# A change to a kernel

A Trainium2 kernel in raw Bass. Each change is traced through the code before it is run; then its result is given, and at the end why.

## The inputs

The reference program's inputs, by name, type and shape:

~~~text
x: float32 [32, 128, 128]
cond_1024: float32 [32, 128]
L0_cond_W_z: float32 [128, 128]
L0_cond_U_z: float32 [128, 128]
L0_cond_C_z: float32 [128, 128]
L0_cond_b_z: float32 [128]
L0_cond_W_r: float32 [128, 128]
L0_cond_U_r: float32 [128, 128]
L0_cond_C_r: float32 [128, 128]
L0_cond_b_r: float32 [128]
L0_cond_W: float32 [128, 128]
L0_cond_U: float32 [128, 128]
L0_cond_C: float32 [128, 128]
L0_cond_b: float32 [128]
L0_attn_W_in: float32 [128, 648]
L0_attn_conv_w: float32 [384, 16]
L0_attn_conv_b: float32 [384]
L0_attn_dt_bias: float32 [8]
L0_attn_A_log: float32 [8]
L0_attn_D: float32 [8]
L0_attn_init_states: float32 [8, 32, 64]
L0_attn_norm_w: float32 [256]
L0_attn_W_out: float32 [256, 128]
L0_attn_W_nl: float32 [128, 128]
L0_attn_b_nl: float32 [128]
L0_cond2_WQ_w: float32 [128, 1024]
L0_cond2_WQ_b: float32 [1024]
L0_cond2_WK_w: float32 [128, 1024]
L0_cond2_WK_b: float32 [1024]
L0_cond2_WV_w: float32 [128, 1024]
L0_cond2_WV_b: float32 [1024]
L0_cond2_WO_w: float32 [1024, 128]
L0_cond2_WO_b: float32 [128]
L0_ffn_router_kernel_DE: float32 [128, 8]
L0_ffn_kernel_gating_EDF: float32 [8, 128, 256]
L0_ffn_kernel_up_EDF: float32 [8, 128, 256]
L0_ffn_kernel_down_EFD: float32 [8, 256, 128]
L1_cond_Wx: float32 [128, 512]
L1_cond_Wh: float32 [128, 512]
L1_cond_b: float32 [512]
L1_attn_wq: float32 [128, 128]
L1_attn_bq: float32 [128]
L1_attn_wk: float32 [128, 128]
L1_attn_bk: float32 [128]
L1_attn_wv: float32 [128, 128]
L1_attn_bv: float32 [128]
L1_attn_wo: float32 [128, 128]
L1_attn_bo: float32 [128]
L1_attn_rel_bias: float32 [32, 16]
L1_cond2_Wx: float32 [128, 512]
L1_cond2_Wh: float32 [128, 512]
L1_cond2_b: float32 [512]
L1_ffn_sw1: float32 [128, 256]
L1_ffn_sw2: float32 [128, 256]
L1_ffn_sw3: float32 [256, 128]
L1_ffn_ew1: float32 [8, 128, 256]
L1_ffn_ew2: float32 [8, 128, 256]
L1_ffn_ew3: float32 [8, 256, 128]
L1_ffn_rw: float32 [128, 8]
L1_ffn_rb: float32 [8]
~~~

## The kernel

This version passes the check below. Parts that the changes do not touch are left out, as marked.

~~~python
import concourse.bass as bass
from concourse import mybir
from contextlib import ExitStack
from itertools import chain
import struct
F32 = mybir.dt.float32
F32R = mybir.dt.float32r
BF16 = mybir.dt.bfloat16
ALU = mybir.AluOpType
ACT = mybir.ActivationFunctionType
AX = mybir.AxisListType
NB, T, D = 32, 128, 128
# ... lines 13 to 21 left out
    def inc(self, name, *key, by=1):
        self.value[name] = self.value.get(name, 0) + by
        if self.counting:
            self.place[(name, *key)] = self.value[name]
        return self.sem(name), by
    def dma(self, name, *key):
        return self.inc(name, *key, by=16)
    def at(self, name, *key):
        if self.counting:
            return self.sem(name), 1
        return self.sem(name), self.place[(name, *key)]
# ... lines 33 to 65 left out
def act(e, out, in_, func, bias=0.0, scale=1.0):
    return e.activation(out, in_, func, bias=bias, scale=scale)
def stt(e, out, a, s, b, op0, op1):
    return e.scalar_tensor_tensor(out=out, in0=a, scalar=s, in1=b, op0=op0, op1=op1)
# ... lines 70 to 98 left out
        for engine in (k.tensor, k.scalar, k.vector, k.gpsimd, k.sync):
# ... lines 100 to 107 left out
class Kernel:
    def __init__(self, nc, ctx, I, out):
        self.nc, self.ctx, self.I, self.out = nc, ctx, I, out
        self.sig = Signals(nc, ctx)
        self.at, self.inc, self.dma = self.sig.at, self.sig.inc, self.sig.dma
# ... lines 113 to 115 left out
        self.bank = [ctx.enter_context(nc.psum_tensor(f"B{i}", [128, 512], F32)) for i in range(8)]
        with nc.sbuf_tensor("spare", [128, 3072], F32) as self.spare:
# ... lines 118 to 135 left out
    def area(self, base, shape, dt=F32):
# ... lines 137 to 140 left out
        t, at = base
# ... lines 142 to 148 left out
        elif len(shape) == 4:
# ... lines 150 to 211 left out
        at, inc, then = self.at, self.inc, self.then
# ... lines 213 to 221 left out
        inc, then = self.inc, self.then
# ... lines 223 to 241 left out
        I, dma = self.I, self.dma
# ... lines 243 to 255 left out
        at, inc = self.at, self.inc
# ... lines 257 to 269 left out
        at, inc = self.at, self.inc
# ... lines 271 to 279 left out
        at, inc = self.at, self.inc
# ... lines 281 to 307 left out
        at = self.at
# ... lines 309 to 312 left out
        for P, w, bank in zip(self.gru_parts(g, odd), (1, 2, 0), "RRZ"):
# ... lines 314 to 318 left out
        at, inc, gw = self.at, self.inc, self.gw
# ... lines 320 to 328 left out
        for _ in self.gru_inputs_pe(e, 0, 0):
# ... lines 330 to 357 left out
        for _ in range(n):
# ... lines 359 to 366 left out
    def gru_act(self, e):
        at, inc, th = self.at, self.inc, self.gth
        e.wait_ge(*at("gru.cond"))
        for g in range(3):
            act(e, self.gV[:, g, :], self.bank[6][:, g * 32:g * 32 + 32], ACT.Identity,
                bias=self.gb[:, g:g + 1]).then_inc(*inc("gru.V", g))
# ... lines 373 to 384 left out
    def gru_dve(self, e):
        at, inc, gw, gb, th = self.at, self.inc, self.gw, self.gb, self.gth
# ... lines 387 to 396 left out
        for t in range(T):
# ... lines 398 to 400 left out
            stt(e, self.grh[:], th[:, 1, :], 1.0, hp, ALU.add, ALU.mult).then_inc(*inc("gru.rh", t))
            e.wait_ge(*at("gru.tz", t))
            stt(e, self.gq[:], th[:, 0, :], -1.0, hp, ALU.add, ALU.mult).then_inc(*inc("gru.q", t))
            e.wait_ge(*at("gru.hh", t))
            stt(e, self.gzh[:], th[:, 0, :], 1.0, self.ghh[:], ALU.add, ALU.mult).then_inc(*inc("gru.k", t))
# ... lines 406 to 408 left out
            stt(e, hn, self.gq[:], -0.5, self.gzh[:], ALU.mult, ALU.add).then_inc(*inc("gru.h", t))
            yield
    def gru_pool(self, e):
        at, inc = self.at, self.inc
# ... lines 413 to 419 left out
    def lay_mamba(self):
# ... lines 421 to 436 left out
        ar = lambda *s, dt=F32: self.area(w, list(s), dt)
# ... lines 438 to 444 left out
        for wk in range(2):
# ... lines 446 to 449 left out
            self.mw.append(m)
    def mprep_load(self, e):
        I = self.I
# ... lines 453 to 460 left out
        for c in range(2):
            pairs.append((self.nw[:, c:c + 1], col(I["L0_attn_norm_w"][c * 128:c * 128 + 128])))
            for j in range(4):
                pairs.append((self.dcol[32 * j:32 * j + 32, c:c + 1],
                              bc(I["L0_attn_D"][4 * c + j:4 * c + j + 1], 0, 32)))
        for c in range(3):
            pairs.append((self.cb[:, c:c + 1], col(I["L0_attn_conv_b"][c * 128:c * 128 + 128])))
# ... lines 468 to 470 left out
        for _ in range(T - 6):
# ... lines 472 to 477 left out
        for _ in range(14):
# ... lines 479 to 481 left out
        for _ in range(T - 20):
# ... lines 483 to 486 left out
        at, inc = self.at, self.inc
        for _ in range(8):
# ... lines 489 to 507 left out
        at, B = self.at, self.bank[0]
# ... lines 509 to 515 left out
        for _ in range(12):
# ... lines 517 to 522 left out
        at = self.at
        e.wait_ge(*at("mdt.dve", "e"))
        act(e, self.q1, self.q1, ACT.Exp).then_inc(*self.inc("mdt.act", "e"))
        for _ in range(12):
# ... lines 527 to 530 left out
    def mdt_dve(self, e):
        at, then = self.at, self.then
# ... lines 533 to 535 left out
        then(e, e.tensor_tensor(x, P, bc(self.dtb[:], 1, NB), ALU.add), "mdt.dve", "x")
        stt(e, ex, x, -1.0, x, ALU.mult, ALU.min).then_inc(*self.inc("mdt.dve", "e"))
        yield
        e.wait_ge(*at("mdt.act", "e"))
        then(e, ts(e, z, ex, 2.0, ALU.add), "mdt.dve", "z2")
# ... lines 541 to 544 left out
        then(e, ts(e, q, ex, 1 / 19, ALU.mult, 1 / 17, ALU.add), "mdt.dve", "q")
        for k in (15, 13, 11, 9, 7, 5, 3, 1):
            then(e, e.tensor_tensor(q, q, ex, ALU.mult), "mdt.dve", "qm", k)
            then(e, ts(e, q, q, 1.0 / k, ALU.add), "mdt.dve", "qa", k)
# ... lines 549 to 551 left out
        then(e, e.tensor_tensor(x, x, q, ALU.add), "mdt.dve", "dt")
# ... lines 553 to 557 left out
        at, inc = self.at, self.inc
# ... lines 559 to 582 left out
    def conv_act(self, e):
        at, inc = self.at, self.inc
        BI, BT = self.bank[6], self.bank[7]
        def taps_out(n):
# ... lines 587 to 590 left out
            act(e, self.cvb[u % 4][:, c, :], BT[:], ACT.Identity, bias=self.cb[:, c:c + 1]).then_inc(*inc("conv.b", n))
# ... lines 592 to 616 left out
        for _ in range(4):
            yield
        tanh(n - 1)
    def conv_dve(self, e):
        at, inc = self.at, self.inc
        def silu(n):
# ... lines 623 to 625 left out
            if c < 2:
                stt(e, cv[:, c, :], th, 1.0, cv[:, c, :], ALU.add, ALU.mult).then_inc(*inc("conv.silu", n))
            else:
                if u >= 3:
                    e.wait_ge(*at(f"mw{(u - 3) % 2}.pe", "y", (u - 3) // 2 * 4 + 3))
                stt(e, C0[0:64, :], th[64:128, :], 1.0, cv[64:128, c, :], ALU.add, ALU.mult).then_inc(*inc("conv.silu", "C"))
                stt(e, cv[0:64, c, :], th[0:64, :], 1.0, cv[0:64, c, :], ALU.add, ALU.mult).then_inc(*inc("conv.silu", n))
        for _ in range(4):
            yield
        n = 0
        for u in range(8):
            for c in range(3):
# ... lines 638 to 642 left out
                for k in range(NT, 16):
                    if k > NT:
                        e.wait_ge(*at("conv.acc", n, k - 1))
                    stt(e, acc, X[:, :, 1 + k:129 + k], self.cw[:, c, k:k + 1], acc, ALU.mult, ALU.add).then_inc(
# ... lines 647 to 660 left out
        for _ in range(MAMBA_UNIT_TURNS[wk][i]):
            yield
    def mamba_pe(self, e, wk):
        at, inc = self.at, self.inc
        m, pe, dve, a = self.mw[wk], f"mw{wk}.pe", f"mw{wk}.dve", f"mw{wk}.act"
        B0, B1, B2 = self.bank[3 * wk:3 * wk + 3]
# ... lines 667 to 691 left out
        for _ in range(MAMBA_DT_TURNS):
# ... lines 693 to 701 left out
        for i in range(4):
# ... lines 703 to 709 left out
            for j in range(4):
# ... lines 711 to 718 left out
                elif i:
# ... lines 720 to 737 left out
            for h in range(2):
# ... lines 739 to 741 left out
                elif n < 15:
# ... lines 743 to 764 left out
        at, inc = self.at, self.inc
        m, pe, dve, me = self.mw[wk], f"mw{wk}.pe", f"mw{wk}.dve", f"mw{wk}.act"
        B0, B1, B2 = self.bank[3 * wk:3 * wk + 3]
# ... lines 768 to 792 left out
        for _ in range(MAMBA_DT_TURNS):
# ... lines 794 to 844 left out
    def mamba_dve(self, e, wk):
        at, inc, then = self.at, self.inc, self.then
        m, pe, me, a = self.mw[wk], f"mw{wk}.pe", f"mw{wk}.dve", f"mw{wk}.act"
        B0, B1, B2 = self.bank[3 * wk:3 * wk + 3]
        def gate(n):
            z = m["z"][n % 2]
            e.wait_ge(*at(a, "z", n))
            stt(e, z, z, 1.0, B1[:, 0:256], ALU.add, ALU.mult).then_inc(*inc(me, "zz", n))
        for _ in range(MAMBA_DT_TURNS + 4):
# ... lines 854 to 857 left out
        for i in range(4):
# ... lines 859 to 863 left out
            for j in range(4):
                n = 4 * i + j
                b, E = ub[j], m["E"][n % 2]
                if j:
                    gate(n)
                e.wait_ge(*at(pe, "bc", n))
                e.tensor_tensor(m["cbm"][:], B2[:, 256:384], self.triq[:], ALU.mult).then_inc(*inc(me, "cbm", n))
                if n:
                    e.wait_ge(*at(pe, "y", n - 1))
                e.tensor_tensor(m["xdt"][:].rearrange("p (h q) -> p h q", h=8),
                                B2[:, 0:256].rearrange("p (h q) -> p h q", h=8), bc(self.dth[:, b, :], 2, 32),
                                ALU.mult).then_inc(*inc(me, "xdt", n))
                e.wait_ge(*at(a, "ex", n, 1))
                e.wait_ge(*at(me, "cbm", n))
                e.tensor_tensor(E, E, bc(m["cbm"][:], 1, 8), ALU.mult).then_inc(*inc(me, "e", n))
                for _ in range(3):
                    yield
                y = m["y4"][:, j, :]
                e.wait_ge(*at(pe, "y", n))
                e.wait_ge(*at("mdt.act", "c"))
                if j == 0 and i:
                    e.wait_ge(*at(pe, "tr", i - 1, 1))
                then(e, e.tensor_tensor(y.rearrange("p (h q) -> p h q", h=8),
                                        B0[:, 256:512].rearrange("p (h q) -> p h q", h=8), bc(self.ec[:, b, :], 2, 32),
                                        ALU.mult), me, "yh", n)
                then(e, e.tensor_tensor(y, y, B0[:, 0:256], ALU.add), me, "y", n)
                e.tensor_tensor(y, y, m["z"][n % 2], ALU.mult).then_inc(*inc(me, "yz", n))
                yield
            if n < 15:
                gate(n + 1)
            e.wait_ge(*at(a, "ss", n))
            then(e, ts(e, m["ss"][:], m["ss"][:], 1 / 256, ALU.mult, 4e-5, ALU.add), me, "sm", i)
            e.reciprocal(m["ss"][:], m["ss"][:]).then_inc(*inc(me, "sr", i))
            yield
            e.wait_ge(*at(a, "sr", i))
            for j in range(4):
                ts(e, m["y4"][:, j, :], m["y4"][:, j, :], m["ss"][:, j:j + 1], ALU.mult).then_inc(*inc(me, "n", i, j))
            yield
            yield
            yield
            e.wait_ge(*at(a, "sq", i))
            then(e, ts(e, m["tm"][:], m["tm"][:], 1.0, ALU.add), me, "t1", i)
            e.reciprocal(m["tm"][:], m["tm"][:]).then_inc(*inc(me, "tr", i))
            yield
            yield
            e.wait_ge(*at(a, "ts", i))
            e.tensor_tensor(m["tm"][:], m["tm"][:], B0[:], ALU.mult).then_inc(*inc(me, "t", i))
            yield
            e.wait_ge(*at(pe, "nl", i))
            stt(e, flat(self.X, ub), B1[:], self.bnl[:], flat(self.X, ub), ALU.add, ALU.add).then_inc(*inc(me, "X", i))
            yield
    def mamba_pool(self, e, wk):
        for i in range(4):
            ub = UNITS[wk + 2 * i]
            e.wait_ge(*self.at(f"mw{wk}.dve", "X", i))
            e.tensor_tensor(flat(self.X, ub), flat(self.X, ub), flat(self.G, ub), ALU.add).then_inc(
                *self.inc(f"mw{wk}.pool", "X", i))
            if (wk, i) == (0, 3):
                self.cprep_pool(e)
            yield
    def lay_cond2(self):
        sb = self.sb
        self.ckc = sb("ckc", [128, 2, 8])
        self.bo = sb("cbo", [128, 1])
        self.bv = sb("cbv", [128, 8])
        ca = [self.catt, 0]
        ar = lambda *s, dt=F32: self.area(ca, list(s), dt)
        self.WQ, self.WK, self.WO = ar(128, 8, 128), ar(128, 8, 128), ar(128, 8, 128)
        self.Gak = ar(128, NB, 16)
        self.cak = ar(128, NB, 16)
        self.avo = ar(16, NB, 128)
        self.a0 = [ar(16, 512) for _ in range(2)]
        w = [self.work, 7680]
        self.WV = self.area(w, [128, 8, 128])
        self.akb = self.area(w, [128, 8, 2, 32])
        self.avb = self.area(w, [128, 8, 2, 32])
        self.wqT = self.area(w, [128, 8, 128])
        self.bqb = self.area(w, [128, 8, 128])
        self.avt = self.area(w, [64, 8, 128])
        self.wqk = [[self.hr[2 * i + h] for h in range(2)] for i in range(2)]
        w = [self.work, 0]
# ... lines 945 to 951 stand in the diff
    def cond2_biases_load(self, e):
        I = self.I
        e.dma_start(self.bo[:], col(I["L0_cond2_WO_b"])).then_inc(*self.dma("ld.cb"))
        for c in range(8):
            for d, n in ((self.ckc[:, 0, :], "L0_cond2_WQ_b"), (self.ckc[:, 1, :], "L0_cond2_WK_b"),
                         (self.bv, "L0_cond2_WV_b")):
                e.dma_start(d[:, c:c + 1], col(I[n][c * 128:c * 128 + 128])).then_inc(*self.dma("ld.cb"))
    def mamba_end(self, e):
        for wk in range(2):
            e.wait_ge(*self.at(f"mw{wk}.pool", "X", 3))
    def mamba_first_end(self, e):
        e.wait_ge(*self.at("mw0.pool", "X", 3))
        e.wait_ge(*self.at("conv.silu", 23))
    def cprep_load(self, e, queue):
        W = lambda n: self.I[n].rearrange("k (c m) -> k c m", c=8)
        self.mamba_first_end(e)
        if queue == "scalar":
            e.dma_start(self.WK, W("L0_cond2_WK_w")).then_inc(*self.dma("ld.cw1"))
            e.dma_start(self.WQ, W("L0_cond2_WQ_w")).then_inc(*self.dma("ld.cw3"))
        else:
            e.dma_start(self.WV, W("L0_cond2_WV_w")).then_inc(*self.dma("ld.cw2"))
            e.dma_start(self.WO, self.I["L0_cond2_WO_w"].rearrange("(c p) n -> p c n", p=128)).then_inc(
                *self.dma("ld.cw4"))
    def cprep_sp(self, e):
        self.cprep_load(e, "sync")
        e.wait_ge(*self.at("cprep.act", "av", 1))
        self.mamba_end(e)
        for c in range(8):
            for i in range(2):
                e.dma_start(self.avo[2 * c + i:2 * c + i + 1, :, :], self.avt[32 * i:32 * i + 32, c, :]).then_inc(
                    *self.dma("cprep.avo"))
    def cprep_pool(self, e):
        self.mamba_first_end(e)
        for x in (self.akb, self.avb):
            e.memset(x, 0.0).then_inc(*self.inc("cprep.pool"))
    def cprep_pe(self, e):
        at, inc, bank = self.at, self.inc, self.bank
        yield
        self.mamba_first_end(e)
        e.wait_ge(*at("ld.cw1"))
        e.wait_ge(*at("ld.cw2"))
        for c in range(8):
            mm(e, bank[0][:, c * 32:c * 32 + 32], self.WK[:, c, :], self.condT[:], True, True)
            last = mm(e, bank[0][:, 256 + c * 32:288 + c * 32], self.WV[:, c, :], self.condT[:], True, True)
        last.then_inc(*inc("cprep.pe", "akv"))
        e.wait_ge(*at("ld.cw3"))
        for g in range(2):
            for i in range(4):
                last = e.transpose(bank[6 + g][:, i * 128:i * 128 + 128], self.WQ[:, 4 * g + i, :], self.ident[:])
            last.then_inc(*inc("cprep.pe", "wq", g))
        yield
        yield
        e.wait_ge(*at("cprep.dve", "akv"))
        e.wait_ge(*at("ld.cw4"))
        for g in range(2):
            for i in range(4):
                c = 4 * g + i
                last = mm(e, bank[1 + g][0:64, i * 128:i * 128 + 128], self.avb[:, c].rearrange("p i b -> p (i b)"),
                          self.WO[:, c, :], True, True)
            last.then_inc(*inc("cprep.pe", "av", g))
        yield
        yield
        e.wait_ge(*at("cprep.act", "wq", 1))
        for c in range(8):
            last = mm(e, bank[0][:, c * 64:c * 64 + 64], self.wqT[:, c, :], self.akb[:, c].rearrange("p i b -> p (i b)"),
                      True, True)
        last.then_inc(*inc("cprep.pe", "Gak"))
        e.wait_ge(*at("cprep.dve", "bqb"))
        e.wait_ge(*at("cprep.act", "av", 0))
        for c in range(8):
            last = mm(e, bank[1][:, c * 64:c * 64 + 64], self.bqb[:, c, :], self.akb[:, c].rearrange("p i b -> p (i b)"),
                      True, True)
        last.then_inc(*inc("cprep.pe", "cak"))
        yield
    def cprep_act(self, e):
        at, inc = self.at, self.inc
        self.cprep_load(e, "scalar")
        yield
        yield
        for g in range(2):
            e.wait_ge(*at("cprep.pe", "wq", g))
            act(e, self.wqT[:, 4 * g:4 * g + 4, :].rearrange("p c m -> p (c m)"), self.bank[6 + g][:], ACT.Copy).then_inc(
                *inc("cprep.act", "wq", g))
        yield
        def split(i):
            for h in range(2):
                act(e, self.wqk[i][h][0][:], (self.WQ, self.WK)[i][:, 4 * h:4 * h + 4, :].rearrange("p c m -> p (c m)"),
                    ACT.Copy).then_inc(*inc("cprep.act", "w", i, h))
        split(0)
        yield
        for g in range(2):
            e.wait_ge(*at("cprep.pe", "av", g))
            act(e, self.avt[:, 4 * g:4 * g + 4, :].rearrange("p c m -> p (c m)"), self.bank[1 + g][0:64, :],
                ACT.Copy).then_inc(*inc("cprep.act", "av", g))
        yield
        split(1)
        yield
    def cprep_end_act(self, e):
        self.mamba_end(e)
        for B, x, name in ((self.bank[0], self.Gak, "Gak"), (self.bank[1], self.cak, "cak")):
            e.wait_ge(*self.at("cprep.pe", name))
            act(e, x.rearrange("p b (c i) -> p c i b", c=8), B[:].rearrange("p (c i b) -> p c i b", c=8, i=2),
                ACT.Copy).then_inc(*self.inc("cprep.act", name))
    def cprep_dve(self, e):
        at, inc = self.at, self.inc
        yield
        yield
        e.wait_ge(*at("cprep.pe", "akv"))
        e.wait_ge(*at("ld.cb"))
        e.wait_ge(*at("cprep.pool"))
        for i in range(2):
            r = slice(64 * i, 64 * i + 64)
            for d, o, b in ((self.akb, 0, self.ckc[:, 1, :]), (self.avb, 256, self.bv[:])):
                last = e.tensor_tensor(d[r, :, i, :], self.bank[0][r, o:o + 256].rearrange("p (c b) -> p c b", c=8),
                                       bc(b[r], 2, 32), ALU.add)
        last.then_inc(*inc("cprep.dve", "akv"))
        e.tensor_copy(self.bqb, bc(self.ckc[:, 0, :], 2, 128)).then_inc(*inc("cprep.dve", "bqb"))
        yield
        yield
        for i, W in enumerate((self.WQ, self.WK)):
            for h in range(2):
                d = self.wqk[i][h]
                e.wait_ge(*at("cprep.act", "w", i, h))
                e.tensor_tensor(d[1][:], W[:, 4 * h:4 * h + 4, :].rearrange("p c m -> p (c m)"), d[0][:].bitcast(F32),
                                ALU.subtract).then_inc(*inc("cprep.dve", "w", i, h))
            yield
            yield
    def cond2_ring(self, wk, r):
        return self.bank[(3 * wk, 3 * wk + 1, 6 + wk)[r % 3]]
    def cond2_ring_free(self, e, wk, i, r):
        if i == 0 and r < 3:
            return
        if r < 3:
# ... lines 1085 to 1091 stand in the diff
            name = ("cd%d.dve" % wk, "v", i, (p - 19) // 3, (p - 19) % 3)
        e.wait_ge(*self.at(*name))
    def cond2_att(self, wk, i, c):
        return self.at(f"cd{wk}.dve" if c in (3, 7) else f"cd{wk}.pool", "att", i, c)
    def cond2_pe(self, e, wk):
        at, inc = self.at, self.inc
        m, pe, dve, a = self.cd[wk], f"cd{wk}.pe", f"cd{wk}.dve", f"cd{wk}.act"
        Bs = self.bank[3 * wk + 2]
        sT = m["pr"][0]
        for _ in range(COND2_LAG * wk):
            yield
        xr = self.gr[wk]
        e.wait_ge(*at("cprep.act", "cak"))
        e.wait_ge(*at("cprep.dve", "w", 1, 1))
        e.wait_ge(*at("const", "selh", 1))
# ... lines 1107 to 1113 stand in the diff
            if i:
                e.wait_ge(*at(a, "G", i - 1))
            for k, b in enumerate(un):
                mm(e, Bs[96:112, k * 128:k * 128 + 128], self.Gak[:, b, :], self.X[:, b, :], k == 0, True)
            e.wait_ge(*at(dve, "x", i))
            for c in range(8):
                Bk, Bq = self.cond2_ring(wk, 43 * i + 2 * c), self.cond2_ring(wk, 43 * i + 2 * c + 1)
                wq, wk_ = ([x[:, c % 4 * 128:c % 4 * 128 + 128] for x in w_[c // 4]] for w_ in self.wqk)
                self.cond2_ring_free(e, wk, i, 2 * c)
                mm3(e, Bk[:], wk_, [x[:] for x in xr], True, True).then_inc(*inc(pe, "k", i, c))
                self.cond2_ring_free(e, wk, i, 2 * c + 1)
                mm3(e, Bq[:], wq, [x[:] for x in xr], True, True).then_inc(*inc(pe, "q", i, c))
                yield
                yield
                if c:
                    scores(c - 1)
                yield
            scores(7)
            yield
            yield
            e.wait_ge(*at(a, "sT", i))
            for k in range(4):
                last = e.transpose(Bs[:, k * 128:k * 128 + 112], sT[0:112, k * 128:k * 128 + 128], self.ident[0:112, 0:112])
            last.then_inc(*inc(pe, "st", i))
            for _ in range(3):
                yield
            e.wait_ge(*at(dve, "w", i))
            Sv = m["sc"].rearrange("p (b h) j -> p b j h", b=4)
            Av = m["A"].rearrange("p (b j) (q h) -> p b j q h", b=4, q=3)
            for k in range(4):
                last = e.transpose(Bs[0:16, k * 128:k * 128 + 128], Sv[:, k, 3, :], self.ident[:])
            last.then_inc(*inc(pe, "a0", i))
            e.wait_ge(*at(dve, "A", i))
            for j in range(3):
                self.cond2_ring_free(e, wk, i, 16 + j)
                Bt = self.cond2_ring(wk, 43 * i + 16 + j)[:].bitcast(BF16)
                for k in range(4):
                    last = e.transpose(Bt[0:48, k * 128:k * 128 + 128], Av[:, k, j, :, :].rearrange("p q h -> p (q h)"),
                                       self.identb[:])
                last.then_inc(*inc(pe, "At", i, j))
            yield
            e.wait_ge(*at(a, "a0", i))
            if i == 0:
                e.wait_ge(*at("cprep.avo"))
            for k, b in enumerate(un):
                last = mm(e, Bs[:, k * 128:k * 128 + 128], self.avo[:, b, :], self.a0[wk][:, k * 128:k * 128 + 128],
                          k == 0, False)
            def spread(n):
                c, j, r = n // 3, n % 3, 19 + n
                if n < 3:
                    e.wait_ge(*at(a, "AT", i, j))
                self.cond2_ring_free(e, wk, i, r)
                mm(e, self.cond2_ring(wk, 43 * i + r)[:], self.selc[:, 2 * c:2 * c + 2, :].rearrange("p h d -> p (h d)"),
                   m["AT"][:, j, :], True, True).then_inc(*inc(pe, "b", i, c, j))
            def wo(c):
                e.wait_ge(*self.cond2_att(wk, i, c))
                mm(e, Bs[:], self.WO[:, c, :], m["att"][c % 2], False, c == 7).then_inc(*inc(pe, "o", i, c))
            for n in range(2):
                spread(n)
            for n in range(24):
                if n + 2 < 24:
                    spread(n + 2)
                if n % 3 == 1 and n >= 6:
                    wo(n // 3 - 2)
                yield
            for c in (6, 7):
                wo(c)
                yield
            yield
    def cond2_act(self, e, wk):
        at, inc = self.at, self.inc
        m, pe, dve, a = self.cd[wk], f"cd{wk}.pe", f"cd{wk}.dve", f"cd{wk}.act"
        Bs = self.bank[3 * wk + 2]
        S4 = Bs[:].rearrange("p (b j x) -> p b j x", b=4, j=4)[:, :, :, 0:16]
        for _ in range(COND2_LAG * wk):
            yield
        e.wait_ge(*at(f"cd{wk}.pool"))
        def split(i):
            if i:
                e.wait_ge(*at(pe, "q", i - 1, 7))
            act(e, self.gr[wk][0][:], flat(self.X, UNITS[wk + 2 * i]), ACT.Copy).then_inc(*inc(a, "x", i))
        split(0)
# ... lines 1196 to 1207 stand in the diff
            yield
            e.wait_ge(*at(pe, "s", i, 7))
            act(e, m["pr"][0][0:112], Bs[0:112, :], ACT.Copy).then_inc(*inc(a, "sT", i))
            yield
            e.wait_ge(*at(pe, "st", i))
            if i:
                e.wait_ge(*at(pe, "At", i - 1, 2))
            act(e, m["sc"].rearrange("p (b h) j -> p b j h", b=4), S4, ACT.Copy).then_inc(*inc(a, "s", i))
            yield
            e.wait_ge(*at(dve, "sm", i))
            act(e, m["sc"], m["sc"], ACT.Exp, scale=0.125).then_inc(*inc(a, "e", i))
            yield
            yield
            e.wait_ge(*at(pe, "a0", i))
            act(e, self.a0[wk], Bs[0:16, :], ACT.Copy).then_inc(*inc(a, "a0", i))
            for j in range(3):
                Bt = self.cond2_ring(wk, 43 * i + 16 + j)[:].bitcast(BF16)
                e.wait_ge(*at(pe, "At", i, j))
                if i:
                    e.wait_ge(*at(pe, "b", i - 1, 7, 2))
                if i == 0:
                    e.wait_ge(*at(f"cd{wk}.pool", "zero"))
                act(e, m["AT"][0:48, j, :], Bt[0:48, 0:512], ACT.Copy).then_inc(*inc(a, "AT", i, j))
            yield
            for n in range(26):
                if n == 12 and i < 3:
                    split(i + 1)
                yield
            e.wait_ge(*at(pe, "o", i, 7))
            act(e, flat(self.G, un), Bs[:], ACT.Identity, bias=self.bo[:]).then_inc(*inc(a, "G", i))
            yield
    def cond2_dve(self, e, wk):
        at, inc, then = self.at, self.inc, self.then
        m, pe, dve, a = self.cd[wk], f"cd{wk}.pe", f"cd{wk}.dve", f"cd{wk}.act"
        KP, pr, sc, R = m["KP"], m["pr"], m["sc"], m["R"]
        four = lambda x: x.rearrange("p (b t) -> p b t", b=4)
        Av = m["A"].rearrange("p (b j) (q h) -> p b j q h", b=4, q=3)
        Sv = sc.rearrange("p (b h) j -> p b j h", b=4)
        Rv = R.rearrange("p x y -> p (x y)").rearrange("p (b j h) -> p b j h", b=4, j=4)
        S3, R3 = Sv[:, :, 0:3, :], Rv[:, :, 0:3, :]
        for _ in range(COND2_LAG * wk):
            yield
        def split(i):
            e.wait_ge(*at(a, "x", i))
            e.tensor_tensor(self.gr[wk][1][:], flat(self.X, UNITS[wk + 2 * i]), self.gr[wk][0][:].bitcast(F32),
                            ALU.subtract).then_inc(*inc(dve, "x", i))
        split(0)
        for i in range(4):
            un = UNITS[wk + 2 * i]
            def product(c, j):
                Bq, n = self.cond2_ring(wk, 43 * i + 2 * c + 1), 3 * c + j
                if j == 0:
                    e.wait_ge(*at(pe, "q", i, c))
                    e.wait_ge(*at(a, "k", i, c))
                if n >= 6:
                    e.wait_ge(*at(pe, "s", i, (n - 6) // 3))
                elif i and n == 0:
                    e.wait_ge(*self.cond2_att(wk, i - 1, 7))
# ... lines 1266 to 1279 stand in the diff
            S4 = sc.rearrange("p (b h) j -> p b h j", b=4)
            e.wait_ge(*at(a, "s", i))
            then(e, e.tensor_tensor(S4[:, :, :, 3], S4[:, :, :, 3], self.cak[:, un[0]:un[0] + 4, :], ALU.add), dve, "s0", i)
            then(e, red(e, m["m"], sc, ALU.max), dve, "m", i)
            e.tensor_tensor(sc, sc, bc(m["m"], 2, 4), ALU.subtract).then_inc(*inc(dve, "sm", i))
            yield
            e.wait_ge(*at(a, "e", i))
            then(e, red(e, m["sm"], sc, ALU.add), dve, "sum", i)
            then(e, e.reciprocal(m["sm"], m["sm"]), dve, "r", i)
            then(e, e.tensor_tensor(sc, sc, bc(m["sm"], 2, 4), ALU.mult), dve, "w", i)
            if i:
                e.wait_ge(*at(pe, "At", i - 1, 2))
            then(e, e.tensor_copy(Av[:, :, :, 0, :], S3), dve, "A0", i)
            then(e, e.tensor_tensor(R3, S3, Av[:, :, :, 0, :], ALU.subtract), dve, "R0", i)
            then(e, e.tensor_copy(Av[:, :, :, 1, :], R3), dve, "A1", i)
            then(e, e.tensor_tensor(R3, R3, Av[:, :, :, 1, :], ALU.subtract), dve, "R1", i)
            e.tensor_copy(Av[:, :, :, 2, :], R3).then_inc(*inc(dve, "A", i))
            yield
            yield
            for c in range(8):
                if c == 4 and i < 3:
                    split(i + 1)
                for j in range(3):
                    n = 24 + 3 * c + j
                    B = self.cond2_ring(wk, 43 * i + 19 + 3 * c + j)
                    e.wait_ge(*at(pe, "b", i, c, j))
                    if n < 30:
                        e.wait_ge(*at(pe, "s", i, (n - 6) // 3))
                    elif n % 3 < 2:
                        e.wait_ge(*at(f"cd{wk}.pool", i, (n - 30) // 3))
                    else:
                        e.wait_ge(*self.cond2_att(wk, i, (n - 30) // 3))
                    e.tensor_tensor(four(pr[n % 6]), four(B[:]), KP[:, c, :, j:j + 128], ALU.mult).then_inc(
                        *inc(dve, "v", i, c, j))
                    if j < 2:
                        yield
                if c in (3, 7):
                    e.wait_ge(*at(f"cd{wk}.pool", i, c))
                    e.wait_ge(*at(dve, "v", i, c, 2))
                    av = m["att"][c % 2]
                    e.tensor_tensor(av, av, pr[(3 * c + 2) % 6], ALU.add).then_inc(*inc(dve, "att", i, c))
                yield
            yield
            yield
            yield
    def cond2_pool(self, e, wk):
# ... lines 1326 to 1331 stand in the diff
            e.wait_ge(*at("cprep.avo"))
        e.memset(KP[:, :, :, 0:1], 0.0)
        e.memset(KP[:, :, :, 129:130], 0.0).then_inc(*inc(f"cd{wk}.pool"))
        e.memset(m["AT"], 0.0).then_inc(*inc(f"cd{wk}.pool", "zero"))
# ... lines 1336 to 1342 stand in the diff
                yield
                av = m["att"][c % 2]
                u0, u1, u2 = (pr[(3 * c + j) % 6] for j in range(3))
                e.wait_ge(*at(dve, "v", i, c, 1))
                if c >= 2:
                    e.wait_ge(*at(pe, "o", i, c - 2))
                elif i:
                    e.wait_ge(*at(pe, "o", i - 1, c + 6))
                elif c == 0:
                    e.wait_ge(*at("cprep.avo"))
                e.tensor_tensor(av, u0, u1, ALU.add).then_inc(*inc(f"cd{wk}.pool", i, c))
                if c not in (3, 7):
                    e.wait_ge(*at(f"cd{wk}.pool", i, c))
                    e.wait_ge(*at(dve, "v", i, c, 2))
                    e.tensor_tensor(av, av, u2, ALU.add).then_inc(*inc(f"cd{wk}.pool", "att", i, c))
                yield
            yield
            yield
            yield
    def lay_moe(self):
        sb = self.sb
        self.rw = [sb(f"rw{li}", [128, 8]) for li in range(2)]
        self.rb = sb("rb1", [128, 8])
        w = [self.work, 14 * 768]
        ar = lambda *s, dt=F32: self.area(w, list(s), dt)
        self.whi = [self.wr[x][0][:] for x in range(2)] + [self.wres[:, x, :] for x in range(7)]
        self.wlo = [self.wr[x][1][:] for x in range(2)] + [self.wres[:, 7 + x, :] for x in range(7)]
        self.sg = [ar(128, 512) for _ in range(2)]
        self.pu = [ar(128, 512) for _ in range(2)]
        self.hh = [ar(128, 512) for _ in range(4)]
        self.ot = ar(128, 512)
        self.og = ar(128, 512)
        self.Wb = [ar(128, 512) for _ in range(4)]
        self.WT = [ar(8, 512) for _ in range(2)]
        c = [self.catt, 0]
        ar = lambda *s, dt=F32: self.area(c, list(s), dt)
        R = self.rt = {"pr": ar(128, 28, 8)}
        c[1] = 256
        self.wraw = [ar(128, 768) for _ in range(4)]
        R["f1"], R["f2"] = ar(128, 28, 8), ar(128, 28, 8)
        c[1] = 8752
        R["mk"] = ar(128, 28, 8)
        R |= {x: ar(128, 28) for x in ("m1", "m2", "q1")}
        self.wdr = [self.nc.dram_tensor(f"wdr{i}", [8, 512], F32, kind="Internal").ap() for i in range(2)]
    def lay_lstm(self):
        sb = self.sb
        self.lw = sb("lw", [128, 8, 128])
        self.b3 = sb("lb3", [128, 128], BF16)
        self.b4, self.r4 = sb("lb4", [4, 128]), sb("lr4", [4, 128])
        self.q4 = sb("lq4", [4, 128], BF16)
        self.lind = sb("lind", [128, 4, 4, 32], BF16)
        self.lth = sb("lth", [128, 160])
        self.lpq = sb("lpq", [128, 64])
        self.ltc = sb("ltc", [128, 32])
        self.lh = sb("lh", [128, 4, 32])
    def lind_pool(self, e):
        then = self.then
        e.memset(self.b3[:], 0.0).then_inc(*self.inc("const", "b3"))
        then(e, e.memset(self.lind[:], 0.0), "const", "lind0")
        for base in (0, 32, 64):
            yield
            then(e, sel(e, self.lind[:], self.lind[:], ALU.not_equal, 1.0, -base, [[0, 4], [-1, 4], [0, 32]], 1),
                 "const", "lind", base)
    def beats(self, li):
        n = 16 * (8 + li)
        for beat in range(max(MIX_K[li] + n + 6, MIX_T[li] + T)):
            k, t = beat - MIX_K[li], beat - MIX_T[li]
            yield beat, k if 0 <= k < n else None, t if 0 <= t < T else None
    def unit_of(self, li, k):
        E = 8 + li
        return k // (2 * E), k // 2 % E, k % 2
    def route_beat(self, li, u):
        return 16 * u + 16 if li else 16 * u - 15
    def route_units(self, li, u):
        return [] if not li and u > 1 else range(1, 8) if not li and u == 1 else [u]
    def route_parts(self, li, u):
        o = 0 if li or u < 1 else 4 * (u - 1)
        return slice(o, o + 4)
    def chunk(self, t, u):
        return t[:, :, 16 * u:16 * u + 16].rearrange("p b t -> p t b")
# ... lines 1423 to 1426 left out
    def cond2_end(self, e):
        for wk in range(2):
            e.wait_ge(*self.at(f"cd{wk}.act", "G", 3))
    def weight_load(self, e, li, x):
        I = self.I
# ... lines 1432 to 1439 left out
        I, n = self.I, ("L1_cond", "L1_cond2")[li]
# ... lines 1441 to 1447 left out
        I = self.I
# ... lines 1449 to 1454 left out
        at, dma, E = self.at, self.dma, 8 + li
# ... lines 1456 to 1493 left out
        inc, lw = self.inc, self.lw
# ... lines 1495 to 1502 left out
        at, inc, then = self.at, self.inc, self.then
# ... lines 1504 to 1518 left out
        B3, B1 = (x.rearrange("p (s g b) -> p s g b", s=4, b=32) for x in (B[:, 0:384], BO[:, 0:128]))
# ... lines 1520 to 1531 left out
        at, inc = self.at, self.inc
# ... lines 1533 to 1556 left out
        for _ in range(2):
# ... lines 1558 to 1567 left out
    def lstm_step_dve(self, e, li, t):
        at, inc, th, pq = self.at, self.inc, self.lth, self.lpq
# ... lines 1570 to 1572 left out
        self.then(e, stt(e, pq[:], th[:, 0:64], 1.0, th[:, 64:128], ALU.add, ALU.mult), "l.dve", "pq", li, t)
        stt(e, th[:, 96:128], pq[:, 32:64], 0.5, pq[:, 0:32], ALU.mult, ALU.add).then_inc(*inc("l.dve", "D", li, t))
# ... lines 1575 to 1577 left out
        stt(e, self.lh[:, t % 4, :], th[:, 128:160], 1.0, self.ltc[:], ALU.add, ALU.mult).then_inc(*inc("l.dve", "h", li, t))
# ... lines 1579 to 1584 left out
    def route_logits_pe(self, e, li, u):
        if li:
            e.wait_ge(*self.at("l.pool", "h", 1, 16 * u + 15))
        if li or u == 0:
            self.bank7(e, "m.dve", "pr", li, u)
# ... lines 1590 to 1606 left out
    def route_exp_act(self, e, li, u):
        pr, = self.route_tiles(li, u, "pr")
        e.wait_ge(*self.at("m.dve", "sub", li, u))
        act(e, pr, pr, ACT.Exp).then_inc(*self.inc("m.act", "ex", li, u))
# ... lines 1611 to 1619 left out
    def route_max_dve(self, e, li, u):
        at, inc, then = self.at, self.inc, self.then
        n = "m.dve"
        pr, m1 = self.route_tiles(li, u, "pr", "m1")
# ... lines 1624 to 1626 left out
        if li:
            e.wait_ge(*at("ld.rb"))
            then(e, stt(e, pr, P, 0.5, bc(self.rb[:], 1, 4), ALU.mult, ALU.add), n, "pr", li, u)
        else:
            then(e, e.tensor_copy(pr, P), n, "pr", li, u)
            then(e, red(e, m1, pr, ALU.max), n, "max", li, u)
            e.tensor_tensor(pr, pr, bc(m1, 2, 8), ALU.subtract).then_inc(*inc(n, "sub", li, u))
    def route_top_dve(self, e, li, u):
        at, inc, then = self.at, self.inc, self.then
        n = "m.dve"
        pr, f1, f2, mk, m1, m2, q1 = self.route_tiles(li, u, "pr", "f1", "f2", "mk", "m1", "m2", "q1")
        k = len(self.route_units(li, u)) * 4
        if li == 0:
            e.wait_ge(*at("m.act", "ex", li, u))
            then(e, red(e, m1, pr, ALU.add), n, "sum", li, u)
# ... lines 1642 to 1644 left out
            then(e, e.tensor_tensor(pr, pr, bc(m1, 2, 8), ALU.mult), n, "p", li, u)
# ... lines 1646 to 1649 left out
        for i, (m, f) in enumerate(((m1, f1), (m2, f2))):
            then(e, red(e, m, pr, ALU.max), n, "m", li, u, i)
            yield
            then(e, e.tensor_tensor(mk, pr, bc(m, 2, 8), ALU.is_equal), n, "eq", li, u, i)
# ... lines 1654 to 1660 left out
            if i == 0:
                then(e, stt(e, pr, f, -1e30 if li else -4.0, pr, ALU.mult, ALU.add), n, "rest", li, u)
# ... lines 1663 to 1665 left out
    def route_weight_dve(self, e, li, u):
        at, inc, then = self.at, self.inc, self.then
# ... lines 1668 to 1670 left out
        ts(e, m1, q1, -0.5, ALU.mult, 0.5, ALU.add)
        then(e, ts(e, m2, q1, 0.5, ALU.mult, 0.5, ALU.add), n, "w2", li, u)
# ... lines 1673 to 1676 left out
        e.tensor_tensor(f1, f1, f2, ALU.add).then_inc(*inc(n, "W", li, u))
# ... lines 1678 to 1700 left out
    def mix_pe(self, e, li):
        at, inc, E = self.at, self.inc, 8 + li
# ... lines 1703 to 1711 left out
        for beat, k, t in self.beats(li):
# ... lines 1713 to 1716 left out
            for u in range(1 - li, 8):
                if li and beat == self.route_beat(li, u):
                    self.route_logits_pe(e, li, u)
                elif beat == self.route_beat(li, u) + ROUTE_TURN:
# ... lines 1721 to 1740 left out
            if 0 <= d < 16 * E:
# ... lines 1742 to 1744 left out
                elif d == 0 and li == 0:
                    e.wait_ge(*at("m.dve", "pr", 0, 1))
# ... lines 1747 to 1758 left out
        for _ in prep:
            pass
    def silu_act(self, e, li, k):
        at = self.at
# ... lines 1763 to 1767 left out
    def mix_act(self, e, li):
        at, inc, E = self.at, self.inc, 8 + li
# ... lines 1770 to 1779 left out
        for beat, k, t in self.beats(li):
            if t is not None:
                self.lstm_gates_act(e, li, t)
            for u in range(1 - li, 8):
# ... lines 1784 to 1786 left out
                elif beat == r + ROUTE_TURN:
# ... lines 1788 to 1819 left out
        for _ in prep:
# ... lines 1821 to 1828 left out
    def mix_dve(self, e, li):
        at, inc, E = self.at, self.inc, 8 + li
# ... lines 1831 to 1844 left out
        for beat, k, t in self.beats(li):
# ... lines 1846 to 1853 left out
            if k is not None:
# ... lines 1855 to 1865 left out
                elif self.alone(li, k):
# ... lines 1867 to 1869 left out
                h = stt(e, self.hh[m], U, 0.5, src, ALU.mult, ALU.mult) if li else e.tensor_tensor(self.hh[m], U, src, ALU.mult)
# ... lines 1871 to 1876 left out
            if d % (2 * E) == 2 * E - 1 and 0 <= u < 8:
# ... lines 1878 to 1881 left out
                e.tensor_tensor(self.tokens(self.ot) if li else Xu, Xu, O, ALU.add).then_inc(*inc("m.dve", "x", li, u))
            for u in range(1 - li, 8 if li else 2):
# ... lines 1884 to 1888 left out
                elif 0 < r < ROUTE_TURN - 3:
                    for _ in range(3):
                        next(top, None)
                elif 0 < r < ROUTE_TURN:
# ... lines 1893 to 1899 left out
        for _ in prep:
            pass
    def mix_pool(self, e, li):
        at, inc = self.at, self.inc
# ... lines 1904 to 1913 left out
        for _ in fill:
# ... lines 1915 to 1917 left out
        ar = lambda *s, dt=F32: self.area(ca, list(s), dt)
# ... lines 1919 to 1935 left out
        ar = lambda *s, dt=F32: self.area(w, list(s), dt)
# ... lines 1937 to 1949 left out
        I = self.I
# ... lines 1951 to 1957 left out
        at, inc, B = self.at, self.inc, self.bank[7]
# ... lines 1959 to 1978 left out
        at, inc, B = self.at, self.inc, self.bank[7]
# ... lines 1980 to 1991 left out
    def aprep_dve(self, e):
        at, inc, then, rel, relb = self.at, self.inc, self.then, self.rel, self.relb
# ... lines 1994 to 2006 left out
        e.tensor_tensor(self.ab[:, 3:4], self.ab[:, 3:4], self.bank[7][:, 0:1], ALU.add).then_inc(*inc("aprep.dve", "bo"))
# ... lines 2008 to 2017 left out
        at, inc, bank = self.at, self.inc, self.bank
        B1, B2, BV, M0, M1 = bank[0:2], bank[2:4], bank[4:6], bank[6], bank[7]
# ... lines 2020 to 2089 left out
    def attn_act(self, e):
        at, inc = self.at, self.inc
        B2, M0, M1 = self.bank[2:4], self.bank[6], self.bank[7]
        for s, n2, n1, pair in self.attn_slots():
            u = pair(A_PROJ)
            if u is not None:
                e.wait_ge(*at("at.pe", "qk", u))
                for i in range(2):
                    k = dict(bias=self.ab[:, i:i + 1], scale=0.5 * (1.0 if i else 8 ** -0.5))
                    if u:
                        e.wait_ge(*at("at.pool", "qk", u - 1, i))
                    act(e, self.q32[i], M0[:, 256 * i:256 * i + 256], ACT.Identity, **k)
                    if u and i == 0:
                        e.wait_ge(*at("at.scr", u - 1))
                    act(e, self.aq[i][:, 0, :], M0[:, 256 * i:256 * i + 256], ACT.Identity, **k).then_inc(
# ... lines 2105 to 2110 left out
            if u is not None:
# ... lines 2112 to 2114 left out
                elif u == 0:
                    e.wait_ge(*at("at.pool", "fill"))
                V = self.aV[u % 2].rearrange("p (i j g) d -> p i j g d", i=2, g=4)
# ... lines 2118 to 2131 left out
    def attn_dve(self, e):
        at, inc, then = self.at, self.inc, self.then
        B1, B2, BV, nm = self.bank[0:2], self.bank[2:4], self.bank[4:6], self.anm
        self.attn_begin(e)
        for s, n2, n1, pair in self.attn_slots():
            if n2 is not None:
# ... lines 2138 to 2141 left out
                e.tensor_tensor(self.aP[n2 % 4].rearrange("p h q -> p (h q)"), B2[n2 % 2][:],
                                self.bT[:, 4 * g:4 * g + 4, :].rearrange("p h q -> p (h q)"), ALU.add).then_inc(
# ... lines 2144 to 2162 left out
            if u is not None:
                Xu = flat(self.X, PAIRS[u])
                e.wait_ge(*at("at.pe", "wo", u))
                stt(e, Xu, BV[u % 2][:, 0:256], self.ab[:, 3:4], Xu, ALU.add, ALU.add).then_inc(*inc("at.dve", "x", u))
    def afill_pool(self, e):
        inc, then = self.inc, self.then
# ... lines 2169 to 2185 left out
        at, inc, then = self.at, self.inc, self.then
# ... lines 2187 to 2210 left out
    def attn_sp(self, e):
        at, dma = self.at, self.dma
        for u in range(16):
# ... lines 2214 to 2217 left out
            Q, K, sc, y = self.aQ[u % 4], self.aK[u % 4], self.ascr[u % 2], u % 2
            if u >= 2:
                e.wait_ge(*at(f"at.qk{y}", u - 2))
            for i in range(2):
                e.wait_ge(*at("at.act", "qk"[i], u))
                for row in range((1, 3)[i]):
                    e.dma_start(sc[i][row].rearrange("d h t -> h d t"), self.aq[i][:, 0, :]).then_inc(*dma("at.scr", u))
            for i in range(2):
                e.wait_ge(*at("at.pool", "qk", u, i))
                for row, q in ((3, 1), (4, 1), (5, 2)) if i else ((1, 1), (2, 2)):
                    e.dma_start(sc[i][row].rearrange("d h t -> h d t"), self.aq[i][:, q, :]).then_inc(*dma("at.scr", u))
# ... lines 2229 to 2235 left out
            for dst, s, row, n in ((K, 1, 0, 6), (Q, 0, 0, 3), (Q, 0, 3, 2), (Q, 0, 5, 1)):
                src = sc[s][0:n].rearrange("q d h t -> (q d) h t")
# ... lines 2238 to 2277 left out
~~~

## The check

Each version is built for the chip and then run in the instruction-level simulator with its race detector on. The run must end, and the outputs must be finite and agree with the reference within bounds. A version can fail by a data race, a semaphore race, a deadlock, NaN or inf, wrong values, a read of memory that it has not written, or a refusal by the build. The simulator fills memory that was never written with NaN and refuses most reads of bytes that still belong to an earlier tile.

## Change 1, to the kernel above

~~~diff
--- before.py
+++ after.py
@@ -945,7 +945,8 @@
         ar = lambda *s, dt=F32: self.area(w, list(s), dt)
         self.cd = []
         for wk in range(2):
-            self.cd.append({"KP": ar(128, 8, 4, 130), "pr": [ar(128, 512) for _ in range(5)] + [self.spare[:, 512 * wk:512 * wk + 512]], "sc": ar(128, 64, 4),
+            self.cd.append({"KP": ar(128, 8, 4, 130), "pr": [ar(128, 512) for _ in range(5)] + [self.spare[:, 1536 * wk:1536 * wk + 512]],
+                            "q": [self.spare[:, 1536 * wk + x:1536 * wk + x + 512] for x in (512, 1024)], "sc": ar(128, 64, 4),
                             "m": ar(128, 64), "sm": ar(128, 64), "R": ar(128, 64, 4),
                             "A": ar(128, 4 * 3, 48, dt=BF16), "AT": ar(128, 3, 512, dt=BF16),
                             "att": [ar(128, 512) for _ in range(2)]})
@@ -1085,7 +1086,9 @@
             i, r = i - 1, r + 43
         p = r - 3
         if p < 16:
-            name = ("cd%d.dve" % wk, "p", i, p // 2, 2) if p % 2 else ("cd%d.act" % wk, "k", i, p // 2)
+            if p % 2:
+                e.wait_ge(*self.at("cd%d.dve" % wk, "p", i, p // 2, 1))
+            name = ("cd%d.act" % wk, "q" if p % 2 else "k", i, p // 2)
         elif p < 19:
             name = ("cd%d.act" % wk, "AT", i, p - 16)
         else:
@@ -1107,7 +1110,8 @@
         for i in range(4):
             un = UNITS[wk + 2 * i]
             def scores(c):
-                e.wait_ge(*at(dve, "p", i, c, 2))
+                e.wait_ge(*at(dve, "p", i, c, 1))
+                e.wait_ge(*at(f"cd{wk}.pool", "p", i, c))
                 for j in range(3):
                     last = mm(e, Bs[32 * j:32 * j + 32, :], self.selh[:, c, :], m["pr"][(3 * c + j) % 6], c == 0, c == 7)
                 last.then_inc(*inc(pe, "s", i, c))
@@ -1196,12 +1200,18 @@
         for i in range(4):
             un = UNITS[wk + 2 * i]
             for c in range(8):
-                Bk = self.cond2_ring(wk, 43 * i + 2 * c)
+                Bk, Bq = self.cond2_ring(wk, 43 * i + 2 * c), self.cond2_ring(wk, 43 * i + 2 * c + 1)
                 e.wait_ge(*at(pe, "k", i, c))
                 if i:
                     e.wait_ge(*at(dve, "v", i - 1, c, 2))
                 act(e, m["KP"][:, c, :, 1:129], Bk[:].rearrange("p (b t) -> p b t", b=4), ACT.Identity,
                     bias=self.ckc[:, 1, c:c + 1]).then_inc(*inc(a, "k", i, c))
+                e.wait_ge(*at(pe, "q", i, c))
+                if c >= 2:
+                    e.wait_ge(*at(f"cd{wk}.pool", "p", i, c - 2))
+                elif i:
+                    e.wait_ge(*at(f"cd{wk}.pool", "p", i - 1, c + 6))
+                act(e, m["q"][c % 2], Bq[:], ACT.Identity, bias=self.ckc[:, 0, c:c + 1]).then_inc(*inc(a, "q", i, c))
                 yield
                 yield
                 yield
@@ -1266,14 +1276,11 @@
                 stt(e, four(pr[n % 6]), four(Bq[:]), self.ckc[:, 0, c:c + 1], KP[:, c, :, j:j + 128], ALU.add,
                     ALU.mult).then_inc(*inc(dve, "p", i, c, j))
             for c in range(8):
-                if c:
-                    product(c - 1, 2)
                 yield
                 product(c, 0)
                 yield
                 product(c, 1)
                 yield
-            product(7, 2)
             yield
             yield
             yield
@@ -1326,6 +1333,7 @@
         at, inc = self.at, self.inc
         m, pe, dve = self.cd[wk], f"cd{wk}.pe", f"cd{wk}.dve"
         KP, pr = m["KP"], m["pr"]
+        four = lambda x: x.rearrange("p (b t) -> p b t", b=4)
         self.mamba_end(e)
         if wk:
             e.wait_ge(*at("cprep.act", "cak"))
@@ -1336,7 +1344,18 @@
         for _ in range(COND2_LAG * wk):
             yield
         for i in range(4):
-            for _ in range(30):
+            for c in range(8):
+                yield
+                yield
+                e.wait_ge(*at(f"cd{wk}.act", "q", i, c))
+                if c >= 2:
+                    e.wait_ge(*at(pe, "s", i, c - 2))
+                elif i and c == 0:
+                    e.wait_ge(*self.cond2_att(wk, i - 1, 7))
+                e.tensor_tensor(four(pr[(3 * c + 2) % 6]), four(m["q"][c % 2]), KP[:, c, :, 2:130], ALU.mult).then_inc(
+                    *inc(f"cd{wk}.pool", "p", i, c))
+                yield
+            for _ in range(6):
                 yield
             for c in range(8):
                 yield
~~~

### Trace

**Step 1. The hunks in order.**
- Layout: `pr[5]` of worker wk moves from `spare[512*wk:+512]` to `spare[1536*wk:+512]`. New `m["q"]` holds two [128, 512] slices at offsets 512 and 1024 past `1536*wk`.
- `cond2_ring_free`: the q banks are now freed by DVE `p,…,1` plus ACT `q`, no longer by DVE `p,…,2`.
- `scores(c)`: waits on DVE `p,i,c,1` and Pool `p,i,c`.
- `cond2_act`: a new activation after `k` copies Bq plus bias into `m["q"][c%2]` and increments `cd.act`.
- `cond2_dve`: both calls of `product(…, 2)` are gone.
- `cond2_pool`: defines `four`; eight new multiplies per i write `pr[(3c+2)%6]` and increment `cd.pool`; `range(30)` yields become 8·3 + 6.

**Step 2. Do the spare slices fit and stay apart?** Worker 0 has pr 0:512 and q 512:1024, 1024:1536. Worker 1 has pr 1536:2048 and q 2048:2560, 2560:3072. `"spare", [128, 3072]` ends exactly there. The slices are disjoint. Whether another tile shares columns 1024:3072 sits in left-out lines. The first ACT write follows `e.wait_ge(*at(f"cd{wk}.pool"))`, whose increment follows `self.mamba_end(e)`. That covers what ends with mamba; nothing printed shows another user.

**Step 3. Are the new operands legal and written?** The Pool multiply reads `m["q"]` and `KP[:, c, :, 2:130]` and writes `pr`, all SBUF fp32, so the Trainium skill's PSUM rule that GpSimd has no access to PSUM is kept. Shapes are [128, 4, 128] three times. The ACT operand is Bq[:] at [128, 512], with bias [128, 1] in column c of `ckc[:, 0]`. `ckc` is loaded under `ld.cb`; `cprep_dve` waits for it, and PE waits `cprep.dve w 1 1` before any `k` or `q`, so ACT's read is ordered behind the load. KP columns 1:129 come from ACT `k,i,c`, issued before ACT `q,i,c`. ScalarE's queue is strict FIFO, and the q value on `cd.act` counts the k increment below it. Column 129 comes from Pool's memset; ACT waits on that count before it signals any q, so Pool's wait on q orders the read as well, without needing the Q7 cores to be a barrier.

**Step 4. Are the numbers of the semaphores sound?** `place` records a running count per name. `cd.act` is raised only by ACT and `cd.pool` only by Pool in the printed lines. Pool now counts 1 (border), 2 (`zero`), 3 to 10 for `p,0,0..7`, then the `(0,c)` and `att` increments. Every waiter asks by key, so the shifted values are recomputed. The key `("p", i, c)` is distinct from `(i, c)`. No wait asks any longer for `p,…,2`: the ring and the score wait were both changed.

**Step 5. Slot reuse of `pr`.** The Pool slots are (3c+2)%6: c=0 gives 2, c=1 gives 5, c=2 gives 2, c=7 gives 5.
- Middle trip c=4: slot 2 was read by `s,i,2`; Pool waits `at(pe, "s", i, c - 2)`. Closed.
- i=1, c=0: slot 2 was last read by Pool's own `att,0,6`, slot 5 by DVE's `att,0,7`. Pool waits `self.cond2_att(wk, i - 1, 7)`, which is DVE's. That add itself waited for Pool's `(0,7)`, a higher count than `att,0,6`, so both reads are complete. c=1 needs no second wait because the same queue has already stopped at c=0.
- After the scores, DVE writes n=26 to slot 2 behind `s,i,6`, and n=29 to slot 5 behind `s,i,7`. PE waited for Pool's p before those scores.
- At i=0, `pr[2]` of worker 0 is words 5184:5696 of `work`, below cprep's 7680. Worker 1's pr begins at 13600, above `avt`, which ends at 12800.

**Step 6. Reuse of KP and q.** ACT overwrites KP[c] in i=1 after `v,0,c,2`. Does that include Pool's new reader? DVE's v for c=0 waits on `s,0,6`, and that score followed Pool's `p,0,6`, so p 0 to 6 are done; v for c≥1 follows `s,0,7`. Closed. For q, c=2 waits `p,i,0`. In i=1, c=0 waits `p,0,6` and c=1 waits `p,0,7`, each the last reader of that parity.

**Step 7. The ring.** PE's `k` at c=2 is r=4, p=1: it waits DVE `p,i,0,1` and ACT `q,i,0`, the last two readers of that bank. `q` at c=2 is r=5, p=2: ACT `k,i,1`. r=16 gives p=13: q of c=6, both waits. r=18 gives p=15: q of c=7. At i=1, r=0 becomes 43 with p=40, the v branch. The added wait stands after `i, r = i - 1, r + 43`, so its i is right.

**Step 8. Can the queues block?** Take turns within one i. PE issues k,q(c) at 3c and s(c) at 3c+5; ACT k,q(c) at 3c; DVE products at 3c+1 and 3c+2; Pool p(c) at 3c+2. Act q(c) needs PE q(c) in the same turn and p(c-2) at 3c-4. Pool p(c) needs act q(c) at 3c and s(c-2) at 3c-1. s(c) needs p(c) three turns earlier. PE k(c) needs act q(c-2) at 3c-6. All edges lead to an earlier turn, or from ACT to PE in the same turn, with PE needing only earlier ones. Pool's total of 24+6 yields equals 30, so the second half keeps its place. At i=1, p(1,0) falls about turn 59 and DVE's `att,0,7` about 53. The other worker is the same chain, lagged. No cycle is found.

**Step 9. ACT and DVE on one PSUM bank.** `product(c, 0)` waits PE `q` and ACT `k`; ACT's q activation follows `k` at once. Both then read Bq, the same bank in all four quadrants, and nothing orders the two reads. Is that a fault here? The Trainium skill's PSUM page says that on silicon even a ScalarE read with a VectorE read of one bank and quadrant raises `PSUM_COLLISION`, with wrong data. So on the chip this is a real hazard. In the simulator both are reads and no byte changes; a detector of conflicting accesses needs a write, unless it also models banks for reads. The printed lines do not settle whether it does. Writes to the bank are ordered on both sides by step 7.

**Step 10. Values.** Previously slot 2 was (Bq + bias)·KP shifted by 2. Now ACT rounds Bq + bias to fp32 and Pool multiplies by the same KP columns. The result agrees within fp32 rounding.

**Step 11. Weighing.** Buffers, counts, ring frees and turns all close. The riskiest new access is Pool's write of `pr[2]` and `pr[5]` across the i boundary, closed by `e.wait_ge(*self.cond2_att(wk, i - 1, 7))`. Two doubts remain: the unordered ACT and DVE reads of Bq, which would be a bank conflict (B) if the detector counts reads against reads, and unseen users of `spare`. The forecast is a pass, with B as the main alternative.

Verdict before the run: it passes the check (chance of passing: 64 in 100).

### Result

The version failed with a data race.

~~~text
PsumBankConflict: PSUM bank conflict (core 0): DVE READ(B1) and the earlier Activation READ(B1) both use PSUM bank 1, partitions 0-31, and nothing orders them: the earlier instruction is Activation instruction #966 and engine DVE is only synchronized with Activation instructions through #965.
Prior Instruction I-20745 : ACT Activation wait:S[s_cd0.pe]>=2 out=[dt.float32@spare_set+512:[[3072, 128], [1, 512]]] in=[dt.float32@B1_set:[[512, 128], [1, 512]], dt.float32@ckc_set:[[16, 128], [1, 1]], 1, 0] func=ActivationFunctionType.Identity  update:S[s_cd0.act]++1
Current Instruction I-27825 : DVE TensorScalarPtr wait:S[s_cd0.act]>=2 out=[dt.float32@work_set+4160:[[18944, 128], [1, 512]]] in=[dt.float32@B1_set:[[512, 128], [1, 512]], dt.float32@ckc_set:[[16, 128], [1, 1]], dt.float32@work_set:[[18944, 128], [130, 4], [1, 128]]] op0=AluOpType.add reverse0=False op1=AluOpType.mult reverse1=False apply_transpose=False is_tensor_scalar_addr=False is_scalar_tensor_tensor=True is_tensor_tensor_scan=False negate_second_output=False  update:S[s_cd0.dve]++1
~~~

## Trying a fix

Step 9 found this: Activation #966 is `q,0,0`, raising `s_cd0.act` to 3; DVE's `product(0, 0)` waits only for 2, `k,0,0` (#965), and both read B1. DVE must wait for `q`, whose count includes `k`; worker 1 shares the line.

~~~diff
--- before.py
+++ after.py
@@ -1269,5 +1269,5 @@
                 if j == 0:
                     e.wait_ge(*at(pe, "q", i, c))
-                    e.wait_ge(*at(a, "k", i, c))
+                    e.wait_ge(*at(a, "q", i, c))
                 if n >= 6:
                     e.wait_ge(*at(pe, "s", i, (n - 6) // 3))
~~~

Each `product(c, 0)` now starts after ACT's last read of Bq, and `product(c, 1)` follows on DVE's queue. No count changes. The new edge makes DVE depend on Pool `p(c-2)`, hence on `s(c-4)` and DVE's own products of c-4, all earlier, so no cycle appears. PE already frees the bank behind both readers. The remaining doubt is a hidden user of the widened `spare` columns in left-out lines; a pass is likely. Chance of passing: 84 in 100.

The patched version passed the check.

The run confirms the wait on `q`; the patched version was not run on a chip. It cures the fault: the bank's two readers now run one after the other, and the new edge is the missing one. Given up is the overlap of ACT's `q` copy with DVE's first product. Pool's multiply and the ring change stay. The `spare` columns met no complaint in this check. No other printed place needs the same mend.

## Why change 1 failed

The deciding rule is on the Trainium skill's PSUM page: two engines on one bank and quadrant at the same time collide, a read against a read included. Before the change DVE was the only reader of Bq, and ACT's `k` activation read the other ring bank, Bk, so a wait on `k` was enough.

By that page a chip raises `PSUM_COLLISION` (status 1004) and can return wrong data when the reads overlap. `k` releases DVE just as ACT goes on to `q`, so overlap is likely; the failing version was not run on one.

The trace in hindsight. Step 9 found the pair and named the hazard on a chip, but left the outcome of the check open: "a detector of conflicting accesses needs a write, unless it also models banks for reads". The message settles it: the check does count two unordered reads of one bank. Step 11 itself named the bank conflict as its main alternative, B, and the PSUM page cited in step 9 counts reads against reads. Step 11 nevertheless ranked a pass above an unclosed hazard.

Step 9's remark that step 7 orders the writes is right but does not bear on two readers.

Step 8 puts s(c) at 3c+5 and p(c) three turns earlier for every c, but `scores(7)` stands right after the loop, at turn 24 and not 26, one turn after p(7) at 23. That edge still leads to an earlier turn, so the finding of no cycle is not touched. The trace's other doubt, unseen users of `spare`, brought no complaint in this check: the patched version uses the same slices and passed.

To carry over. When a change brings a second engine to a PSUM bank and quadrant that another engine uses, require an order between the two accesses, even where both are reads. A wait on the instruction before the access does not supply it.
